# A change to a kernel

A Trainium2 kernel in raw Bass. Each change is traced through the code before it is run; then its result is given, and at the end why.

## The inputs

The reference program's inputs, by name, type and shape:

~~~text
x: float32 [32, 128, 2048]
itok_B_1_7: int32 [32]
itok_B_1_14: int32 [32]
L0_cond_weight: float32 [2048, 2048]
L0_cond_bias: float32 [2048]
L0_cond_lora_a_weights: float32 [8, 16, 2048]
L0_cond_lora_b_weights: float32 [8, 2048, 16]
L0_cond_scaling_factors: float32 [8]
L1_cond_weight: float32 [16, 2048, 2048]
~~~

## The kernel

This version passes the check below. Parts that the changes do not touch are left out, as marked.

~~~python
from contextlib import ExitStack
import concourse.bass as bass
from concourse import mybir
F32 = mybir.dt.float32
F32R = mybir.dt.float32r
I32 = mybir.dt.int32
ALU = mybir.AluOpType
P = 128
NB = 32
T = 16
HT = 8
G = 4
NG = 2
NQ = 8
NA = 8
RANK = 16
NW = 16
C1 = 4
PART = (1, 0, 3, 2)
NU = 8
K = 7
NRAW = 8
NS = 6
NOST = 4
IDS = 5 * NB + 3
STEP = 2048.0
WARM = 12
MM = 0.2267
STEP_US = 48 * MM
LEAD = 13.0
X_ROLE = {"b11": (0, 0), "b12": (0, 1), "b21": (1, 0), "b22": (1, 1)}
W_ROLE = {"a11": (0, 0), "a12": (0, 1), "a21": (1, 0), "a22": (1, 1)}
X_PLAIN = (("x", 0, 0), ("x", 1, 0), ("x", 0, 0), ("t", 0), ("x", 1, 1), ("x", 1, 1), ("t", 1))
X_ADDED = {2: (0, 1), 3: (1, 1), 4: (0, 1), 6: (1, 0)}
X_SAVED = {2: 0, 3: 1}
W_PLAIN = (("w", 0, 0), ("w", 0, 1), ("s", 0), ("s", 1), ("s", 2), ("s", 3), ("w", 1, 1))
UNIT = (1, 0, -1, 0, 1, 0, 1)
SLOT = ({"X": 0, "Y": 1, "Q": 2, "Z": 1}, {"X": 2, "Y": 1, "Q": 0, "Z": 1})
TARGET = ("X", "Y", "Q", "X", "X", "Z", "X")
HOME = {"Y": (0, 0), "Z": (0, 1), "X": (1, 0), "Q": (1, 1)}
MADE_OF = ((1, 0), (1, 1), (0, 0), (0, 1))
MADE_AS = (2, 0, 1, 3)
MADE_FROM = 10.0
MADE_EVERY = 18.0
class Eight:
    t = ("b11", "b21", "b11", "b21", "b12", "b22", "b12", "b22")
    w = ("a11", "a12", "a21", "a22", "a11", "a12", "a21", "a22")
# ... lines 48 to 55 left out
    w_need = ("a11", "a12", "a21", "a22")
    w_done = (("a11", 4), ("a12", 5), ("a21", 6), ("a22", 7))
class Seven:
# ... lines 59 to 65 left out
    last = {0: 1, 1: 5, 3: 4, 2: 6}
    x_need = ("b11", "b12", "b22", "b21")
    x_done = (("b11", 3), ("b12", 4), ("b22", 5), ("b21", 6))
    w_need = ("a21", "a22", "a11", "a12")
    w_done = (("a21", 3), ("a11", 4), ("a12", 5), ("a22", 6))
PLAIN = (0, 1)
FORM = [Eight if q in PLAIN else Seven for q in range(NG * K)]
STEPS = [(q, i) for q in range(NG * K) for i in range(len(FORM[q].t))]
NSTEP = len(STEPS)
BEGIN = [STEPS.index((q, 0)) for q in range(NG * K)]
MADE = [(role, h) for role in FORM[2].w_need for h in range(2)]
def last_step(q, blk):
    return BEGIN[q] + FORM[q].last[blk]
def evicts(s):
    q, i = STEPS[s]
    return FORM[q].blk[i] is not None
# ... lines 82 to 88 left out
        before = [u for u in range(s) if sets[u] == side]
# ... lines 90 to 105 left out
SETS, X_SLOT, X_STEP, PRIOR_EV, PRIOR_X = place_steps()
def place_tiles(needs, dones):
    slots, freed = [dict(zip(needs[0], range(4)))], [{}]
    for q in range(1, NG * K):
        was = dones[q - 1]
        slots.append({role: slots[-1][old] for role, (old, _) in zip(needs[q], was)})
        freed.append({role: (old, BEGIN[q - 1] + i) for role, (old, i) in zip(needs[q], was)})
    return slots, freed
XS, X_FREED = place_tiles([f.x_need for f in FORM], [f.x_done for f in FORM])
WS, W_FREED = place_tiles([f.w_need for f in FORM], [f.w_done for f in FORM])
# ... lines 116 to 143 left out
def cost_of(b):
    if b[0] == "S":
        return (12 if b[4] == 0 else 6) * MM
    return {"W": 12 * MM, "LA": 2.1, "LB": 0.24}[b[0]]
def program(nc, xt, x1, a0, w0, w1, bt, bias, ids, scal, eye, out):
    blocks = plan_blocks()
    at = {b: n for n, b in enumerate(blocks)}
# ... lines 151 to 155 left out
    end1 = te[at["W", NSTEP - 1, 3]]
    def t_of(s):
        if s < 0:
            return s * STEP_US
        return ts[at["W", s, 0]] if s < NSTEP else end1 + (s - NSTEP) * STEP_US
    def ev_key(s, ot):
        return te[at["W", s, ot if s == NSTEP - 1 else 3]] + 0.4 + 0.1 * ot
    def made_key(p):
        return MADE_FROM + MADE_EVERY * p
    def s_slot(b):
        return (3 * b[3] + b[4]) % NS
    def yadd_key(q, ot):
        key = te[at["LB", q, ot]] + 0.3
        if q == 0 and ot >= HT:
            key = max(key, end1 + (7.4 if ot < 12 else 17.0) + 0.2 * ot)
        return key
    def first_free(n):
        if n < 4:
            return max(s for s in range(NSTEP) if X_SLOT[s] == n // 2)
        return max(w for w in range(2 * NSTEP) if w % 3 == n - 4) // 2
    splits = []
    for s, (q, i) in enumerate(STEPS):
        for h in range(2):
            key = t_of(s) + (24 * h - 48) * MM + (3.2 if FORM[q] is Seven and (i, h) == (4, 0) else 0.25)
            splits.append((key - (6.0 if s == 0 else 0.0), "W", (s, h)))
        if X_STEP[s] == s:
            for c in range(2):
                splits.append((t_of(s - 1) + 0.2 + 1.6 * c - (6.0 if s == 0 else 0.0), "T", (s, c)))
    weights = [b for b in blocks if b[0] == "S"]
    for n, b in enumerate(weights):
        if n >= NS:
# ... lines 187 to 191 left out
        key = end1 + 0.2 + 1.5 * (n - 2) if 2 <= n < NS else free + 0.2
# ... lines 193 to 215 left out
    splits.sort(key=lambda t: (t[0], t[1], t[2]))
    number = {(kind, *index): n for n, (_, kind, index) in enumerate(splits)}
    split_key = {(kind, *index): key for key, kind, index in splits}
    def lo_key(*what):
        return split_key[what] + 1.2
    loads = []
    for q in range(NG * K):
        n = q % K
        for role in X_ROLE:
            for c in range(2):
                if q == 0:
                    key = -30.0 + {"b11": 1.5, "b21": 6.0, "b12": 16.0, "b22": 18.0}[role] + 1.2 * c
                else:
                    key = lo_key("T", X_FREED[q][role][1], c) + 1.5
                loads.append((key, "x", (q, role, c)))
                if n in X_SAVED:
                    loads.append((key + 22.0, "xsave", (q, role, c)))
        for role in W_ROLE:
            for h in range(2):
                if q == 0:
                    key = -30.0 + {"a11": 1.0, "a12": 4.0, "a21": 10.0, "a22": 13.0}[role] + 1.2 * h
                else:
                    key = lo_key("W", W_FREED[q][role][1], h) + 1.5
                loads.append((key, "w", (q, role, h)))
    for p in range(8):
        for i in range(4):
            loads.append((made_key(p) - 12.0 + 0.1 * i, "made", (p, i)))
        for i, after in ((1, 3.0), (0, 6.0), (2, 9.0), (3, 12.0)):
            loads.append((made_key(p) + after, "keep", (p, i)))
    tile_no = [None] * NRAW
    free_at = []
    for role in ("a21", "a11", "a12", "a22"):
# ... lines 248 to 254 left out
    for key, kind, index in splits:
        if kind not in ("S", "BS"):
            continue
        what = (kind, *index)
# ... lines 259 to 261 left out
        raw_fill[what] = fills[k]
        loads.append((free_at[k], "raw", what))
        raw_user[k], free_at[k] = what, key + 1.5
    adds, sums = [], []
    for q in range(NG * K):
        n, s0 = q % K, BEGIN[q]
        for role in ("a11", "a22"):
            for h in range(2):
                if UNIT[n]:
                    if q == 0:
                        key = {"a11": -28.0, "a22": 0.0}[role] + 4.0 * h
                    else:
                        key = lo_key("W", W_FREED[q][role][1], h) + 11.0
                    adds.append((key, "unit", (q, role, h)))
        if n in X_ADDED:
            for role in X_ROLE:
                for c in range(2):
                    adds.append((lo_key("T", X_FREED[q][role][1], c) + 10.5, "acc", (q, role, c)))
        if FORM[q] is Eight:
            continue
        for h in range(2):
            adds.append((t_of(s0 - 2 + h) + 0.3, "s1", (q, h)))
            adds.append((t_of(s0 + h) + 0.3, "s2", (q, h)))
            adds.append((t_of(s0 + 2) + 0.3 + 2.5 * h, "s4", (q, h)))
            adds.append((t_of(s0 + 3) + 0.3 + 2.5 * h, "s3", (q, h)))
        for c in range(2):
            sums.append((t_of(s0 - 1) + 6.0 + 0.1 * c, "t3", (q, c)))
            sums.append((t_of(s0 - 1) + 8.3 if c == 0 else t_of(s0) + 6.5, "t2", (q, c)))
            sums.append((t_of(s0) + 8.0 + 0.1 * c, "t4", (q, c)))
            sums.append((t_of(s0 + 1) + 8.0 + 0.1 * c, "t1", (q, c)))
# ... lines 292 to 299 left out
                for name, (q, i) in (("z", z_at[blk]), ("w", w_at[blk])):
                    sums.append((t_of(BEGIN[q] + i) + 8.3 + 0.1 * oh, name, (g, blk, oh)))
    for p in range(8):
        for i, kind in enumerate(("m1", "m2", "m3", "m4")):
            adds.append((made_key(p) + 3.0 * i, kind, (p,)))
    for key, kind, index in splits:
        if kind == "S" and index[2] // 2 == PART[index[1]]:
            adds.append((key - 1.0, "eye", index))
    adds.sort(key=lambda t: (t[0], t[1], t[2]))
    pool_no, count = {}, 0
    for _, kind, index in adds:
        if kind != "acc":
            count += 1
            pool_no[(kind, *index)] = count
    sums.sort()
# ... lines 315 to 324 left out
    def out_no(q, kc, b):
        return (q * C1 + kc) * G + b
# ... lines 327 to 366 left out
    loads.sort(key=lambda t: (t[0], t[1], t[2]))
    with ExitStack() as ctx:
        def sem(name):
            return ctx.enter_context(nc.semaphore(name))
        def sb(name, shape, dt=F32, where=ctx):
            return where.enter_context(nc.sbuf_tensor(name, shape, dt))
# ... lines 373 to 375 left out
        sorted_f = sb("sorted_f", [P, NB])
# ... lines 377 to 381 left out
            acc = sb("acc", [P, 3, 4, 2048], where=one)
            xb = sb("xb", [P, 4, 2, 1024], where=one)
            wb = sb("wb", [P, 4, 2, 1024], where=one)
            tx = sb("tx", [P, 2, 2, 2048], F32R, where=one)
# ... lines 386 to 397 left out
        wide = first[0:NB, 0:P]
# ... lines 399 to 407 left out
        below, put, ones = (first[0:NB, c:c + NB] for c in (812, 844, 876))
        rank, odd_i = first[0:NB, 908:909], first[0:NB, 912:912 + NB + 1].bitcast(I32)
        pick = acc[:, 1, 2, 0:NB * NA].rearrange("p (b a) -> p b a", a=NA)
        bank = [ctx.enter_context(nc.psum_tensor(f"acc{i}", [P, 512], F32)) for i in range(8)]
        acca = bank[7]
        s_ids = sem("s_ids")
        s_eye = sem("s_eye")
        s_const = sem("s_const")
# ... lines 416 to 418 left out
        s_put = sem("s_put")
        s_order = sem("s_order")
        s_mask = sem("s_mask")
        s_xb = [[sem(f"s_xb{i}_{c}") for c in range(2)] for i in range(4)]
        s_xa = [[sem(f"s_xa{i}_{c}") for c in range(2)] for i in range(4)]
        s_xv = [[sem(f"s_xv{i}_{c}") for c in range(2)] for i in range(4)]
        s_wb = [[sem(f"s_wb{i}_{c}") for c in range(2)] for i in range(4)]
        s_ml = [[sem(f"s_ml{i}_{c}") for c in range(4)] for i in range(2)]
        s_mv = [[sem(f"s_mv{i}_{c}") for c in range(4)] for i in range(2)]
        s_y0 = [[sem(f"s_y0_{i}_{c}") for c in range(4)] for i in range(3)]
        s_pool = sem("s_pool")
# ... lines 430 to 432 left out
        s_mm = sem("s_mm")
# ... lines 434 to 440 left out
        s_ya = sem("s_ya")
        s_ev1 = sem("s_ev1")
        s_out = [sem(f"s_out{i}") for i in range(NOST)]
        w_sums = nc.dram_tensor("w_sums", (4, 2, 2, 2, P, 1024), F32).ap()
        x_sums = nc.dram_tensor("x_sums", (NG, 2, 2, 2, 2, P, 1024), F32).ap()
        y0 = nc.dram_tensor("y0", (NB, 2, P, 1024), F32).ap()
        added_no, saved_no = {}, {}
        added, kept = [0] * 4, [0] * 4
        for q in range(NG * K):
            for role in X_ROLE:
                k = XS[q][role]
                if q % K in X_ADDED:
                    added[k] += 16
# ... lines 454 to 457 left out
        def x_tile(q, role, c):
            return xb[:, XS[q][role], c, :]
        def w_tile(q, role, h):
            return wb[:, WS[q][role], h, :]
        def x_ready(eng, q, role, c):
            if (q, role) in added_no:
                eng.wait_ge(s_xa[XS[q][role]][c], added_no[q, role])
            else:
                eng.wait_ge(s_xb[XS[q][role]][c], 16 * (q + 1))
        def x_saved(eng, q, role, c):
            if (q, role) in saved_no:
                eng.wait_ge(s_xv[XS[q][role]][c], saved_no[q, role])
        def w_loaded(eng, q, role, h):
            eng.wait_ge(s_wb[WS[q][role]][h], 16 * (q + 1))
        def w_ready(eng, q, role, h):
            if ("unit", q, role, h) in pool_no:
                eng.wait_ge(s_pool, pool_no["unit", q, role, h])
            else:
                w_loaded(eng, q, role, h)
        def ev_done(eng, s, ot):
            eng.wait_ge(s_copy if (s, ot) in by_copy else s_ev, ev_no[s, ot])
        def blk_view(slot, blk):
            return acc[:, slot, blk, :].rearrange("p (b m) -> p b m", b=G)
        def tile_view(slot, blk, ot):
            return blk_view(slot, blk)[:, :, P * ot:P * ot + P]
        def made_tile(p, i):
            c = (4 * (p % 2) + i) * 1024
            return acc[:, 2].rearrange("p k n -> p (k n)")[:, c:c + 1024]
        def made_loaded(eng, p, i):
            eng.wait_ge(s_ml[p % 2][i], 16 * (p // 2 + 1))
        def made_kept(eng, p, i):
            eng.wait_ge(s_mv[p % 2][i], 16 * (p // 2 + 1))
        def bank_at(s, ot):
            return bank[4 * SETS[s] + ot]
        def by_batch(t):
            return t[:].rearrange("p (b n) -> p b n", b=G)
        def lb_bank(q, ot):
            if ot < 8:
                return ot % 4
            return 4 + (ot % 4 if q else ot % 3)
        def la_bank(q):
            return bank[7] if q else bank[3]
        def acca_of(q, b):
            return la_bank(q)[32 * b:32 * b + 32, P * b:P * b + P]
        def s_bank(kc, b):
            return bank[4 * (kc % 2) + b]
        def x_half(q, kh, b):
            return ystage[:, 1, b, :] if (q, kh) == (0, 1) else xst[:, b, :]
        def load_order(eng, what, q):
            top = (NB, NW, NA, 2)[what]
            lo, hi = (G * q, G * q + G) if what < 3 else (q, q + 1)
            _, values = nc.values_load_multi_w_load_instructions(
                order_i[0:1, what, lo:hi], engines=[eng.engine], min_val=0, max_val=top - 1)
            return values
        def load_flags(eng, what, top):
            _, values = nc.values_load_multi_w_load_instructions(
                order_i[0:1, what, 0:NQ], engines=[eng.engine], min_val=0, max_val=top)
            return values
# ... lines 516 to 535 left out
        for n, (key, kind, index) in enumerate(splits):
            scalar_tasks.append((key, "hi", n, index))
            vector_tasks.append((key + 1.2, "lo", n, index))
        for key, s, ot in fast:
            scalar_tasks.append((key, "ev", 0, (s, ot)))
        for key, s, ot in slow:
            vector_tasks.append((key, "ev", 0, (s, ot)))
        for key, kind, index in sums:
# ... lines 544 to 554 left out
        scalar_tasks.sort(key=lambda t: (t[0], t[2], t[1], t[3]))
        vector_tasks.sort(key=lambda t: (t[0], t[2], t[1], t[3]))
        before_ev = {}
        for n, (_, what, _, index) in enumerate(vector_tasks):
# ... lines 559 to 568 left out
        def _(eng):
            registers = {}
            def order(what, q):
                if (what, q) not in registers:
                    registers.pop((what, q - 3), None)
                    registers[what, q] = load_order(eng, what, q)
                return registers[what, q]
            def load_x(q, role, c):
# ... lines 577 to 586 left out
                else:
# ... lines 588 to 590 left out
                    src = x_sums[g, i, k, j, c]
                eng.dma_start(x_tile(q, role, c), src).then_inc(s_xb[slot][c], 16)
            def save_x(q, role, c):
                k, j = X_ROLE[role]
                x_ready(eng, q, role, c)
                eng.dma_start(x_sums[q // K, X_SAVED[q % K], k, j, c], x_tile(q, role, c))\
                    .then_inc(s_xv[XS[q][role]][c], 16)
            def load_w(q, role, h):
                n = q % K
                if q:
                    eng.wait_ge(s_lo, number["W", W_FREED[q][role][1], h] + 1)
                o, k = W_ROLE[role]
                what = W_PLAIN[n]
                if what[0] == "w":
                    src = w0[2 * what[1] + o, 2 * what[2] + k, h]
                else:
                    if q < K:
                        made_kept(eng, MADE.index((role, h)), MADE_AS.index(what[1]))
                    src = w_sums[what[1], o, k, h]
                eng.dma_start(w_tile(q, role, h), src).then_inc(s_wb[WS[q][role]][h], 16)
            def load_made(p, i):
                role, h = MADE[p]
                o, k = W_ROLE[role]
                if p >= 2:
                    made_kept(eng, p - 2, i)
                    eng.wait_ge(s_pool, pool_no["m4", p - 2])
                big_o, big_k = MADE_OF[i]
                eng.dma_start(made_tile(p, i), w0[2 * big_o + o, 2 * big_k + k, h]).then_inc(s_ml[p % 2][i], 16)
            def keep_made(p, i):
                role, h = MADE[p]
                o, k = W_ROLE[role]
                eng.wait_ge(s_pool, pool_no[("m2", "m1", "m3", "m4")[i], p])
                eng.dma_start(w_sums[MADE_AS[i], o, k, h], made_tile(p, i)).then_inc(s_mv[p % 2][i], 16)
            def store_y0(g, name, blk):
                slot, (big_o, big_j) = SLOT[g][name], HOME[name]
                o, j = blk // 2, blk % 2
                if name == "Q":
                    for oh in range(2):
                        eng.wait_ge(s_sum, sum_no["w", g, blk, oh])
                else:
                    s = last_step(K * g + {"Y": 1, "Z": 5, "X": 6}[name], blk)
                    for ot in range(4):
                        ev_done(eng, s, ot)
                b0 = 16 * g + 4 * (2 * big_j + j)
                dst = y0[b0:b0 + G, big_o, :, 512 * o:512 * o + 512].rearrange("b p n -> p b n")
                eng.dma_start(dst, blk_view(slot, blk)).then_inc(s_y0[slot][blk], 16)
            def y0_stored(slot, blks=range(4)):
                for blk in blks:
                    eng.wait_ge(s_y0[slot][blk], 64 if slot == 1 else 32)
            def load_raw(what):
# ... lines 641 to 651 left out
                cond = {"cond": order(3, q)[0], "cond_hint": False} if j == 2 else {}
                eng.dma_start(raw[:, k, :], src, **cond).then_inc(s_raw[k], 16)
            eng.dma_start(ids_i, ids).then_inc(s_ids, 16)
            eng.dma_start(eye_s[:], eye).then_inc(s_eye, 16)
            ordered = False
            for key, kind, index in loads:
                if kind in ("raw", "la", "xs", "y") and not ordered:
                    ordered = True
                    eng.wait_ge(s_order, 4)
                if kind == "x":
                    if index[:2] != (0, "b11"):
# ... lines 663 to 684 left out
                elif kind == "xs":
# ... lines 686 to 692 left out
                    src = xt[bass.ds(order(0, q)[b], 1), kh].rearrange("a p n -> (a p) n")
                    eng.dma_start(x_half(q, kh, b), src).then_inc(s_xs[kh], 16)
                elif kind == "y":
                    q, half, part, b = index
# ... lines 697 to 702 left out
                    elif b == 0:
                        if part == 0:
                            eng.wait_ge(s_mm, at["LA", 0, 1] + 1)
                        y0_stored(2, (2 * part, 2 * part + 1))
                    done = s_ys[2 if part == 1 else half]
                    src = y0[bass.ds(order(0, q)[b], 1), half].rearrange("a p n -> (a p) n")
                    eng.dma_start(ystage[:, half, b, cols], src[:, cols]).then_inc(done, 16)
                elif kind == "out":
                    q, kc, b = index
# ... lines 712 to 722 left out
        def _(eng):
# ... lines 724 to 726 left out
            def beside(eng, s):
                if s in before_ev:
                    eng.wait_ge(*before_ev[s])
                eng.wait_ge(s_mm, at["W", s, 3] + 1)
            for key, kind, index in adds:
                if kind == "acc":
                    q, role, c = index
# ... lines 734 to 736 left out
                    eng.dma_start(x_tile(q, role, c), x1[q // K, 2 * big_k + k, 2 * big_j + j, c],
                                  accum_op=ALU.add).then_inc(s_xa[XS[q][role]][c], 16)
                    continue
                if kind == "unit":
                    q, role, h = index
                    w_loaded(eng, q, role, h)
                    v = w_tile(q, role, h).rearrange("p (s n) -> p s n", s=2)[:, :, 256 * h:256 * h + P]
                    ins = eng.tensor_tensor(v, v, eye_s[:], ALU.add if UNIT[q % K] > 0 else ALU.subtract)
                elif kind == "s1":
                    q, h = index
                    beside(eng, BEGIN[q] - 3 + h)
                    w_loaded(eng, q, "a21", h)
                    w_ready(eng, q, "a22", h)
                    a21, a22 = w_tile(q, "a21", h), w_tile(q, "a22", h)
                    ins = eng.tensor_tensor(a21, a21, a22, ALU.add)
                elif kind == "s2":
                    q, h = index
                    beside(eng, BEGIN[q] - 1 + h)
                    eng.wait_ge(s_lo, number["W", BEGIN[q], h] + 1)
                    eng.wait_ge(s_pool, pool_no["s1", q, h])
                    s1, a11 = w_tile(q, "a21", h), w_tile(q, "a11", h)
                    ins = eng.tensor_tensor(a11, s1, a11, ALU.subtract)
                elif kind == "s4":
                    q, h = index
                    beside(eng, BEGIN[q] + 1)
                    eng.wait_ge(s_lo, number["W", BEGIN[q] + 1, h] + 1)
                    eng.wait_ge(s_pool, pool_no["s2", q, h])
                    s2, a12 = w_tile(q, "a11", h), w_tile(q, "a12", h)
                    ins = eng.tensor_tensor(a12, a12, s2, ALU.subtract)
                elif kind == "s3":
                    q, h = index
                    beside(eng, BEGIN[q] + 2)
                    eng.wait_ge(s_lo, number["W", BEGIN[q] + 2, h] + 1)
                    eng.wait_ge(s_pool, pool_no["s4", q, h])
                    s2, a22 = w_tile(q, "a11", h), w_tile(q, "a22", h)
                    ins = eng.tensor_tensor(s2, a22, s2, ALU.subtract)
                elif kind in ("m1", "m2", "m3", "m4"):
                    p, = index
                    a21, a22, a11, a12 = (made_tile(p, i) for i in range(4))
                    if kind == "m1":
                        made_loaded(eng, p, 0)
                        made_loaded(eng, p, 1)
                        ins = eng.tensor_tensor(a22, a21, a22, ALU.subtract)
                    elif kind == "m2":
                        made_loaded(eng, p, 2)
                        eng.wait_ge(s_pool, pool_no["m1", p])
                        ins = eng.tensor_tensor(a21, a11, a21, ALU.add)
                    elif kind == "m3":
                        eng.wait_ge(s_pool, pool_no["m2", p])
                        ins = eng.tensor_tensor(a11, a11, a22, ALU.add)
                    else:
                        made_loaded(eng, p, 3)
                        eng.wait_ge(s_pool, pool_no["m3", p])
                        ins = eng.tensor_tensor(a12, a11, a12, ALU.subtract)
                else:
                    q, kc, u, j = index
                    what = ("S", q, kc, u, j)
                    eng.wait_ge(s_raw[raw_of[what]], raw_fill[what])
                    t, c = raw[:, raw_of[what], :], 2 * u % 4
                    for s2 in range(2):
                        v = t[:, 512 * s2 + P * (c + s2):512 * s2 + P * (c + s2) + P]
                        ins = eng.tensor_tensor(v, v, eye_s[:, 0], ALU.add)
                ins.then_inc(s_pool, 1)
        @block.scalar
        def _(eng):
            for c in range(2):
                eng.dma_start(x_tile(0, "b11", c), x1[0, 0, 0, c]).then_inc(s_xb[0][c], 16)
            eng.wait_ge(s_ones, 1)
            eng.copy(tiny[:, 1:2], tiny[:, 0:1])
            for key, what, n, index in scalar_tasks:
                if what == "ev1":
                    q, kc, b = index
                    if n >= NOST:
                        eng.wait_ge(s_out[n % NOST], 16 * (n // NOST))
                    eng.wait_ge(s_mm, at["S", q, kc, NU - 1, max(0, b - 1)] + 1)
                    eng.copy(ost[:, n % NOST, :], s_bank(kc, b)[:]).then_inc(s_ev1, 1)
                    continue
                if what == "ev":
# ... lines 815 to 819 left out
                        eng.wait_ge(s_y0[slot][blk], 16)
                    elif k == 2:
                        for p in (6, 7):
                            for i in range(4):
                                made_kept(eng, p, i)
                    eng.wait_ge(s_mm, at["W", s, ot] + 1)
                    eng.copy(tile_view(slot, blk, ot), by_batch(bank_at(s, ot))).then_inc(s_copy, 1)
                    continue
                kind = splits[n][1]
                if kind == "W":
# ... lines 830 to 833 left out
                    else:
                        eng.wait_ge(s_pool, pool_no[("s2", "s1", "s3", "s4")[i - 2], q, h])
                    tile = 2 * s + h - 3
                    if tile >= 0:
                        eng.wait_ge(s_mm, at["W", tile // 2, 2 * (tile % 2) + 1] + 1)
                elif kind == "T":
                    s, c = index
# ... lines 841 to 843 left out
                    else:
                        eng.wait_ge(s_sum, sum_no[{2: "t2", 3: "t1", 4: "t3", 6: "t4"}[i], q, c])
                    if PRIOR_X[s] is not None:
                        eng.wait_ge(s_mm, at["W", PRIOR_X[s], 3] + 1)
                elif kind == "Y":
                    q, half, b, part = index
                    last_ot = HT * half + (3 if part == 0 else 7)
                    eng.wait_ge(s_ya, T * q + last_ot + 1)
                    if q:
                        eng.wait_ge(s_mm, at["S", q - 1, C1 - 1, 7 if half else 3, 2] + 1)
                    elif half:
                        for blk in range(4):
# ... lines 856 to 873 left out
                else:
# ... lines 875 to 881 left out
                    if m >= 0:
                        eng.wait_ge(s_mm, at[weights[m + 1] if j == 1 else weights[m]] + 1)
                    else:
                        eng.wait_ge(s_mm, at["W", first_free(m + NS), 3] + 1)
                src, hi, _ = split_views(kind, index)
                eng.copy(hi, src).then_inc(s_hi, 1)
        @block.vector
        def _(eng):
# ... lines 890 to 894 left out
            eng.scalar_tensor_tensor(out=base, in0=row_f, scalar=float(NB), in1=index_row,
                                     op0=ALU.mult, op1=ALU.add).then_inc(s_key, 1)
            eng.wait_ge(s_count, 1)
            before, after = (acca[0:NB, c:c + NB + 1] for c in (0, NB + 1))
# ... lines 899 to 902 left out
            eng.scalar_tensor_tensor(out=pair, in0=odd_i, scalar=STEP, in1=after,
                                     op0=ALU.mult, op1=ALU.add).then_inc(s_key, 1)
            eng.wait_ge(s_key, 6)
            eng.scalar_tensor_tensor(out=key_t, in0=pair, scalar=STEP, in1=base,
                                     op0=ALU.min, op1=ALU.subtract).then_inc(s_key, 1)
            eng.wait_ge(s_key, 7)
            eng.tensor_scalar(below, key_t[:, 0:NB], key_t[:, NB:NB + 1], 0.0, ALU.is_gt, ALU.add, accum_out=rank)\
                .then_inc(s_key, 1)
            eng.wait_ge(s_key, 8)
            eng.tensor_scalar(put, places, rank[:, 0:1], None, ALU.is_equal).then_inc(s_key, 1)
            eng.tensor_copy(wide, id7_col.to_broadcast([NB, P])).then_inc(s_key, 1)
            for key, what, n, index in vector_tasks:
                if what == "order":
                    eng.wait_ge(s_put, 1)
                    eng.tensor_copy(order_i[:, 0:2, :].rearrange("p k b -> p (k b)"), acca[0:1, 128:128 + 2 * NB])\
                        .then_inc(s_order, 1)
                    eng.wait_ge(s_put, 2)
                    eng.tensor_copy(sorted_f[:], bank[6][:, 0:NB]).then_inc(s_order, 1)
                    eng.wait_ge(s_order, 2)
                    eng.tensor_copy(order_i[:, 2, :], sorted_f[0:1]).then_inc(s_order, 1)
                    quads = order_i[:, 1, :].rearrange("p (q b) -> p q b", b=G)
                    eng.tensor_tensor(order_i[:, 3, 0:NQ], quads[:, :, 2], quads[:, :, 3], ALU.not_equal)\
                        .then_inc(s_order, 1)
                    continue
                if what == "mask":
# ... lines 928 to 934 left out
                    eng.wait_ge(s_mask, 2)
                    eng.tensor_reduce(mask[:], pick, mybir.AxisListType.X, ALU.add).then_inc(s_mask, 1)
                    eng.wait_ge(s_mask, 3)
                    continue
                if what in ("t1", "t2", "t3", "t4"):
# ... lines 940 to 946 left out
                    elif what == "t2":
                        eng.wait_ge(s_lo, number["T", BEGIN[q], c] + 1)
                        eng.wait_ge(s_sum, sum_no["t3", q, c])
                        x_saved(eng, q, "b11", c)
                        ins = eng.tensor_tensor(b11, b11, b12, ALU.add)
                    elif what == "t4":
                        eng.wait_ge(s_lo, number["T", BEGIN[q] + 1, c] + 1)
                        eng.wait_ge(s_sum, sum_no["t2", q, c])
                        x_saved(eng, q, "b21", c)
                        ins = eng.tensor_tensor(b21, b21, b11, ALU.subtract)
# ... lines 957 to 1008 left out
                if what == "ev":
# ... lines 1010 to 1028 left out
                    else:
                        ev_done(eng, BEGIN[q] + {1: 0, 4: 3, 5: 2}[i], ot)
                    eng.wait_ge(s_mm, at["W", s, ot] + 1)
                    got = by_batch(bank_at(s, ot))
                    if k == 5 and opens:
# ... lines 1034 to 1043 left out
                if kind == "BS":
                    _, two = index[1:]
                    src = raw[0:2 * RANK, raw_of[(kind,) + index], :]
                    eng.tensor_tensor(bs[64:96, two, :], src, bs[0:32, two, :], ALU.subtract).then_inc(s_lo, 1)
                    continue
                src, hi, lo = split_views(kind, index)
                eng.tensor_tensor(lo, src, hi, ALU.subtract).then_inc(s_lo, 1)
        @block.tensor
        def _(eng):
# ... lines 1053 to 1058 left out
            ins.then_inc(s_count, 1)
            eng.wait_ge(s_hi, 1)
            for i in range(WARM):
                eng.matmul(bank[0][:], tx[:, 0, 0, 0:P], tx[:, 0, 0, 0:512], start=True, stop=True)
            for blk in blocks:
                if blk[0] == "W":
                    _, s, ot = blk
                    if blk == ("W", 0, 1):
                        eng.wait_ge(s_key, 9)
                        eng.matmul(acca[0:1, 128:128 + NB], index_col, put, start=True, stop=True)
                        eng.matmul(acca[0:1, 128 + NB:128 + 2 * NB], id14_col, put, start=True, stop=True)\
                            .then_inc(s_put, 1)
                        eng.wait_ge(s_key, 10)
                        eng.matmul(bank[6][:, 0:NB], wide, put, start=True, stop=True).then_inc(s_put, 1)
                    if blk == ("W", 1, 2):
                        eng.wait_ge(s_order, 2)
                    if blk == ("W", NSTEP - 8, 0):
                        eng.wait_ge(s_order, 4)
                        differ = load_flags(eng, 3, 1)
                    q, i = STEPS[s]
# ... lines 1079 to 1090 left out
                    for kt in range(4):
# ... lines 1092 to 1096 left out
                        ins = eng.matmul(dst, wl, xh, start=False, stop=(kt == 3), skip_group_check=True)
                    ins.then_inc(s_mm, 1)
                elif blk[0] == "LA":
                    _, q, kh = blk
# ... lines 1101 to 1181 left out
def kernel(x, itok_B_1_7, itok_B_1_14, L0_cond_weight, L0_cond_bias, L0_cond_lora_a_weights,
# ... lines 1183 to 1188 left out
    at = np.arange(NB)
# ... lines 1190 to 1198 left out
    arrays = {
# ... lines 1200 to 1207 left out
        "ids": c(np.hstack([np.tile(id14, (NB, 1)), id14[:, None], np.tile(at, (NB, 1)), at[:, None],
                            np.asarray(itok_B_1_7)[:, None], at[:, None] < at, STEP * (at[:, None] > at),
                            np.tile(places, (NB, 1))]).astype(np.int32)),
        "scal": c(np.broadcast_to(np.concatenate([np.asarray(L0_cond_scaling_factors), np.arange(NA)])
                                  .astype(np.float32), (P, 2 * NA))),
        "eye": np.tile(np.eye(P, dtype=np.float32), (1, 2)),
    }
    nc = bacc.Bacc("TRN2", target_bir_lowering=False, num_devices=1, dynamic_dma_scratch_size=1024)
    aps = {name: nc.dram_tensor(name, a.shape, mybir.dt.from_np(a.dtype), kind="ExternalInput").ap()
           for name, a in arrays.items()}
    o = nc.dram_tensor("out", (NB, P, T * P), F32, kind="ExternalOutput").ap()
# ... lines 1219 to 1222 left out
~~~

## The check

Each version is built for the chip and then run in the instruction-level simulator with its race detector on. The run must end, and the outputs must be finite and agree with the reference within bounds. A version can fail by a data race, a semaphore race, a deadlock, NaN or inf, wrong values, a read of memory that it has not written, or a refusal by the build. The simulator fills memory that was never written with NaN and refuses most reads of bytes that still belong to an earlier tile.

## Change 1, to the kernel above

~~~diff
--- before.py
+++ after.py
@@ -33,15 +33,16 @@
 X_PLAIN = (("x", 0, 0), ("x", 1, 0), ("x", 0, 0), ("t", 0), ("x", 1, 1), ("x", 1, 1), ("t", 1))
 X_ADDED = {2: (0, 1), 3: (1, 1), 4: (0, 1), 6: (1, 0)}
 X_SAVED = {2: 0, 3: 1}
-W_PLAIN = (("w", 0, 0), ("w", 0, 1), ("s", 0), ("s", 1), ("s", 2), ("s", 3), ("w", 1, 1))
+W_PLAIN = (("w", 0, 0), ("w", 0, 1), ("s", 0), ("s", 0), ("w", 0, 0), ("s", 0), ("w", 1, 1))
+W_ADDED = {3: ("w", 0, 0), 4: ("w", 1, 0), 5: ("s", 1)}
 UNIT = (1, 0, -1, 0, 1, 0, 1)
 SLOT = ({"X": 0, "Y": 1, "Q": 2, "Z": 1}, {"X": 2, "Y": 1, "Q": 0, "Z": 1})
 TARGET = ("X", "Y", "Q", "X", "X", "Z", "X")
 HOME = {"Y": (0, 0), "Z": (0, 1), "X": (1, 0), "Q": (1, 1)}
 MADE_OF = ((1, 0), (1, 1), (0, 0), (0, 1))
-MADE_AS = (2, 0, 1, 3)
+MADE_AS = {0: 0, 2: 1}
 MADE_FROM = 10.0
-MADE_EVERY = 18.0
+MADE_EVERY = 16.5
 class Eight:
     t = ("b11", "b21", "b11", "b21", "b12", "b22", "b12", "b22")
     w = ("a11", "a12", "a21", "a22", "a11", "a12", "a21", "a22")
@@ -66,9 +67,9 @@
     last = {0: 1, 1: 5, 3: 4, 2: 6}
     x_need = ("b11", "b12", "b22", "b21")
     x_done = (("b11", 3), ("b12", 4), ("b22", 5), ("b21", 6))
-    w_need = ("a21", "a22", "a11", "a12")
+    w_need = ("a11", "a21", "a22", "a12")
     w_done = (("a21", 3), ("a11", 4), ("a12", 5), ("a22", 6))
-PLAIN = (0, 1)
+PLAIN = (0,)
 FORM = [Eight if q in PLAIN else Seven for q in range(NG * K)]
 STEPS = [(q, i) for q in range(NG * K) for i in range(len(FORM[q].t))]
 NSTEP = len(STEPS)
@@ -173,14 +174,16 @@
         if n < 4:
             return max(s for s in range(NSTEP) if X_SLOT[s] == n // 2)
         return max(w for w in range(2 * NSTEP) if w % 3 == n - 4) // 2
+    def begins(s):
+        return -6.0 if s == 0 else 4.5 if s == 2 and FORM[0] is Seven else 0.0
     splits = []
     for s, (q, i) in enumerate(STEPS):
         for h in range(2):
             key = t_of(s) + (24 * h - 48) * MM + (3.2 if FORM[q] is Seven and (i, h) == (4, 0) else 0.25)
-            splits.append((key - (6.0 if s == 0 else 0.0), "W", (s, h)))
+            splits.append((key + begins(s), "W", (s, h)))
         if X_STEP[s] == s:
             for c in range(2):
-                splits.append((t_of(s - 1) + 0.2 + 1.6 * c - (6.0 if s == 0 else 0.0), "T", (s, c)))
+                splits.append((t_of(s - 1) + 0.2 + 1.6 * c + begins(s), "T", (s, c)))
     weights = [b for b in blocks if b[0] == "S"]
     for n, b in enumerate(weights):
         if n >= NS:
@@ -224,7 +227,10 @@
         for role in X_ROLE:
             for c in range(2):
                 if q == 0:
-                    key = -30.0 + {"b11": 1.5, "b21": 6.0, "b12": 16.0, "b22": 18.0}[role] + 1.2 * c
+                    at_first = {"b11": 1.5, "b21": 6.0, "b12": 16.0, "b22": 18.0}
+                    if FORM[0] is Seven:
+                        at_first = {"b11": 1.5, "b21": 6.0, "b12": 14.0, "b22": 12.0}
+                    key = -30.0 + at_first[role] + 1.2 * c
                 else:
                     key = lo_key("T", X_FREED[q][role][1], c) + 1.5
                 loads.append((key, "x", (q, role, c)))
@@ -233,15 +239,17 @@
         for role in W_ROLE:
             for h in range(2):
                 if q == 0:
-                    key = -30.0 + {"a11": 1.0, "a12": 4.0, "a21": 10.0, "a22": 13.0}[role] + 1.2 * h
+                    key = -30.0 + {"a11": 1.0, "a12": 4.0, "a21": 10.0, "a22": 11.0}[role] + 1.2 * h
+                    if FORM[0] is Eight and role == "a22":
+                        key += 2.0
                 else:
                     key = lo_key("W", W_FREED[q][role][1], h) + 1.5
                 loads.append((key, "w", (q, role, h)))
     for p in range(8):
         for i in range(4):
             loads.append((made_key(p) - 12.0 + 0.1 * i, "made", (p, i)))
-        for i, after in ((1, 3.0), (0, 6.0), (2, 9.0), (3, 12.0)):
-            loads.append((made_key(p) + after, "keep", (p, i)))
+        for i in MADE_AS:
+            loads.append((made_key(p) + 3.5 + 2.0 * i, "keep", (p, i)))
     tile_no = [None] * NRAW
     free_at = []
     for role in ("a21", "a11", "a12", "a22"):
@@ -269,10 +277,14 @@
             for h in range(2):
                 if UNIT[n]:
                     if q == 0:
-                        key = {"a11": -28.0, "a22": 0.0}[role] + 4.0 * h
-                    else:
-                        key = lo_key("W", W_FREED[q][role][1], h) + 11.0
+                        key = {"a11": -28.0, "a22": 10.0 if FORM[0] is Seven else 0.0}[role] + 4.0 * h
+                    else:
+                        key = lo_key("W", W_FREED[q][role][1], h) + (19.5 if n in W_ADDED else 11.0)
                     adds.append((key, "unit", (q, role, h)))
+        if n in W_ADDED:
+            for role in W_ROLE:
+                for h in range(2):
+                    adds.append((lo_key("W", W_FREED[q][role][1], h) + 9.5, "wacc", (q, role, h)))
         if n in X_ADDED:
             for role in X_ROLE:
                 for c in range(2):
@@ -280,11 +292,21 @@
         if FORM[q] is Eight:
             continue
         for h in range(2):
-            adds.append((t_of(s0 - 2 + h) + 0.3, "s1", (q, h)))
-            adds.append((t_of(s0 + h) + 0.3, "s2", (q, h)))
+            if q == 0:
+                adds.append((11.0 + 4.0 * h, "s1", (q, h)))
+                adds.append((16.0 + 3.0 * h, "s2", (q, h)))
+            else:
+                adds.append((t_of(s0 - 2 + h + (n in W_ADDED)) + 0.3, "s1", (q, h)))
+                adds.append((t_of(s0 + h) + 0.4, "s2", (q, h)))
             adds.append((t_of(s0 + 2) + 0.3 + 2.5 * h, "s4", (q, h)))
             adds.append((t_of(s0 + 3) + 0.3 + 2.5 * h, "s3", (q, h)))
         for c in range(2):
+            if q == 0:
+                sums.append((t_of(1) + 0.5 + 1.5 * c, "t3", (q, c)))
+                sums.append((t_of(1) + 1.0 + 1.5 * c, "t2", (q, c)))
+                sums.append((t_of(1) + 8.0 + 0.1 * c, "t4", (q, c)))
+                sums.append((t_of(1) + 9.0 + 0.1 * c, "t1", (q, c)))
+                continue
             sums.append((t_of(s0 - 1) + 6.0 + 0.1 * c, "t3", (q, c)))
             sums.append((t_of(s0 - 1) + 8.3 if c == 0 else t_of(s0) + 6.5, "t2", (q, c)))
             sums.append((t_of(s0) + 8.0 + 0.1 * c, "t4", (q, c)))
@@ -300,15 +322,15 @@
                 for name, (q, i) in (("z", z_at[blk]), ("w", w_at[blk])):
                     sums.append((t_of(BEGIN[q] + i) + 8.3 + 0.1 * oh, name, (g, blk, oh)))
     for p in range(8):
-        for i, kind in enumerate(("m1", "m2", "m3", "m4")):
-            adds.append((made_key(p) + 3.0 * i, kind, (p,)))
+        for i, kind in enumerate(("m1", "m2")):
+            adds.append((made_key(p) + 4.0 * i, kind, (p,)))
     for key, kind, index in splits:
         if kind == "S" and index[2] // 2 == PART[index[1]]:
             adds.append((key - 1.0, "eye", index))
     adds.sort(key=lambda t: (t[0], t[1], t[2]))
     pool_no, count = {}, 0
     for _, kind, index in adds:
-        if kind != "acc":
+        if kind not in ("acc", "wacc"):
             count += 1
             pool_no[(kind, *index)] = count
     sums.sort()
@@ -409,7 +431,8 @@
         rank, odd_i = first[0:NB, 908:909], first[0:NB, 912:912 + NB + 1].bitcast(I32)
         pick = acc[:, 1, 2, 0:NB * NA].rearrange("p (b a) -> p b a", a=NA)
         bank = [ctx.enter_context(nc.psum_tensor(f"acc{i}", [P, 512], F32)) for i in range(8)]
-        acca = bank[7]
+        spare = 4 * (1 - SETS[0])
+        acca, order_at = bank[spare + 3], bank[spare + 2]
         s_ids = sem("s_ids")
         s_eye = sem("s_eye")
         s_const = sem("s_const")
@@ -423,6 +446,7 @@
         s_xa = [[sem(f"s_xa{i}_{c}") for c in range(2)] for i in range(4)]
         s_xv = [[sem(f"s_xv{i}_{c}") for c in range(2)] for i in range(4)]
         s_wb = [[sem(f"s_wb{i}_{c}") for c in range(2)] for i in range(4)]
+        s_wa = [[sem(f"s_wa{i}_{c}") for c in range(2)] for i in range(4)]
         s_ml = [[sem(f"s_ml{i}_{c}") for c in range(4)] for i in range(2)]
         s_mv = [[sem(f"s_mv{i}_{c}") for c in range(4)] for i in range(2)]
         s_y0 = [[sem(f"s_y0_{i}_{c}") for c in range(4)] for i in range(3)]
@@ -441,12 +465,16 @@
         s_ya = sem("s_ya")
         s_ev1 = sem("s_ev1")
         s_out = [sem(f"s_out{i}") for i in range(NOST)]
-        w_sums = nc.dram_tensor("w_sums", (4, 2, 2, 2, P, 1024), F32).ap()
+        w_sums = nc.dram_tensor("w_sums", (2, 2, 2, 2, P, 1024), F32).ap()
         x_sums = nc.dram_tensor("x_sums", (NG, 2, 2, 2, 2, P, 1024), F32).ap()
         y0 = nc.dram_tensor("y0", (NB, 2, P, 1024), F32).ap()
-        added_no, saved_no = {}, {}
-        added, kept = [0] * 4, [0] * 4
+        added_no, saved_no, summed_no = {}, {}, {}
+        added, kept, summed = [0] * 4, [0] * 4, [0] * 4
         for q in range(NG * K):
+            for role in W_ROLE:
+                if q % K in W_ADDED:
+                    summed[WS[q][role]] += 16
+                    summed_no[q, role] = summed[WS[q][role]]
             for role in X_ROLE:
                 k = XS[q][role]
                 if q % K in X_ADDED:
@@ -468,7 +496,10 @@
             if (q, role) in saved_no:
                 eng.wait_ge(s_xv[XS[q][role]][c], saved_no[q, role])
         def w_loaded(eng, q, role, h):
-            eng.wait_ge(s_wb[WS[q][role]][h], 16 * (q + 1))
+            if (q, role) in summed_no:
+                eng.wait_ge(s_wa[WS[q][role]][h], summed_no[q, role])
+            else:
+                eng.wait_ge(s_wb[WS[q][role]][h], 16 * (q + 1))
         def w_ready(eng, q, role, h):
             if ("unit", q, role, h) in pool_no:
                 eng.wait_ge(s_pool, pool_no["unit", q, role, h])
@@ -487,6 +518,13 @@
             eng.wait_ge(s_ml[p % 2][i], 16 * (p // 2 + 1))
         def made_kept(eng, p, i):
             eng.wait_ge(s_mv[p % 2][i], 16 * (p // 2 + 1))
+        def w_source(eng, q, what, role, h):
+            o, k = W_ROLE[role]
+            if what[0] == "w":
+                return w0[2 * what[1] + o, 2 * what[2] + k, h]
+            if q < K:
+                made_kept(eng, MADE.index((role, h)), 2 * what[1])
+            return w_sums[what[1], o, k, h]
         def bank_at(s, ot):
             return bank[4 * SETS[s] + ot]
         def by_batch(t):
@@ -596,30 +634,24 @@
                 eng.dma_start(x_sums[q // K, X_SAVED[q % K], k, j, c], x_tile(q, role, c))\
                     .then_inc(s_xv[XS[q][role]][c], 16)
             def load_w(q, role, h):
-                n = q % K
                 if q:
                     eng.wait_ge(s_lo, number["W", W_FREED[q][role][1], h] + 1)
-                o, k = W_ROLE[role]
-                what = W_PLAIN[n]
-                if what[0] == "w":
-                    src = w0[2 * what[1] + o, 2 * what[2] + k, h]
-                else:
-                    if q < K:
-                        made_kept(eng, MADE.index((role, h)), MADE_AS.index(what[1]))
-                    src = w_sums[what[1], o, k, h]
+                src = w_source(eng, q, W_PLAIN[q % K], role, h)
                 eng.dma_start(w_tile(q, role, h), src).then_inc(s_wb[WS[q][role]][h], 16)
             def load_made(p, i):
                 role, h = MADE[p]
                 o, k = W_ROLE[role]
                 if p >= 2:
-                    made_kept(eng, p - 2, i)
-                    eng.wait_ge(s_pool, pool_no["m4", p - 2])
+                    if i in MADE_AS:
+                        made_kept(eng, p - 2, i)
+                    else:
+                        eng.wait_ge(s_pool, pool_no[("m1", "m2")[i // 2], p - 2])
                 big_o, big_k = MADE_OF[i]
                 eng.dma_start(made_tile(p, i), w0[2 * big_o + o, 2 * big_k + k, h]).then_inc(s_ml[p % 2][i], 16)
             def keep_made(p, i):
                 role, h = MADE[p]
                 o, k = W_ROLE[role]
-                eng.wait_ge(s_pool, pool_no[("m2", "m1", "m3", "m4")[i], p])
+                eng.wait_ge(s_pool, pool_no[("m1", "m2")[i // 2], p])
                 eng.dma_start(w_sums[MADE_AS[i], o, k, h], made_tile(p, i)).then_inc(s_mv[p % 2][i], 16)
             def store_y0(g, name, blk):
                 slot, (big_o, big_j) = SLOT[g][name], HOME[name]
@@ -727,7 +759,8 @@
             def beside(eng, s):
                 if s in before_ev:
                     eng.wait_ge(*before_ev[s])
-                eng.wait_ge(s_mm, at["W", s, 3] + 1)
+                if s >= 0:
+                    eng.wait_ge(s_mm, at["W", s, 3] + 1)
             for key, kind, index in adds:
                 if kind == "acc":
                     q, role, c = index
@@ -737,6 +770,12 @@
                     eng.dma_start(x_tile(q, role, c), x1[q // K, 2 * big_k + k, 2 * big_j + j, c],
                                   accum_op=ALU.add).then_inc(s_xa[XS[q][role]][c], 16)
                     continue
+                if kind == "wacc":
+                    q, role, h = index
+                    src = w_source(eng, q, W_ADDED[q % K], role, h)
+                    eng.wait_ge(s_wb[WS[q][role]][h], 16 * (q + 1))
+                    eng.dma_start(w_tile(q, role, h), src, accum_op=ALU.add).then_inc(s_wa[WS[q][role]][h], 16)
+                    continue
                 if kind == "unit":
                     q, role, h = index
                     w_loaded(eng, q, role, h)
@@ -744,14 +783,15 @@
                     ins = eng.tensor_tensor(v, v, eye_s[:], ALU.add if UNIT[q % K] > 0 else ALU.subtract)
                 elif kind == "s1":
                     q, h = index
-                    beside(eng, BEGIN[q] - 3 + h)
+                    beside(eng, BEGIN[q] - 3 + h + (q % K in W_ADDED))
                     w_loaded(eng, q, "a21", h)
                     w_ready(eng, q, "a22", h)
                     a21, a22 = w_tile(q, "a21", h), w_tile(q, "a22", h)
                     ins = eng.tensor_tensor(a21, a21, a22, ALU.add)
                 elif kind == "s2":
                     q, h = index
-                    beside(eng, BEGIN[q] - 1 + h)
+                    if q:
+                        beside(eng, BEGIN[q] - 1 + h)
                     eng.wait_ge(s_lo, number["W", BEGIN[q], h] + 1)
                     eng.wait_ge(s_pool, pool_no["s1", q, h])
                     s1, a11 = w_tile(q, "a21", h), w_tile(q, "a11", h)
@@ -770,24 +810,12 @@
                     eng.wait_ge(s_pool, pool_no["s4", q, h])
                     s2, a22 = w_tile(q, "a11", h), w_tile(q, "a22", h)
                     ins = eng.tensor_tensor(s2, a22, s2, ALU.subtract)
-                elif kind in ("m1", "m2", "m3", "m4"):
+                elif kind in ("m1", "m2"):
                     p, = index
-                    a21, a22, a11, a12 = (made_tile(p, i) for i in range(4))
-                    if kind == "m1":
-                        made_loaded(eng, p, 0)
-                        made_loaded(eng, p, 1)
-                        ins = eng.tensor_tensor(a22, a21, a22, ALU.subtract)
-                    elif kind == "m2":
-                        made_loaded(eng, p, 2)
-                        eng.wait_ge(s_pool, pool_no["m1", p])
-                        ins = eng.tensor_tensor(a21, a11, a21, ALU.add)
-                    elif kind == "m3":
-                        eng.wait_ge(s_pool, pool_no["m2", p])
-                        ins = eng.tensor_tensor(a11, a11, a22, ALU.add)
-                    else:
-                        made_loaded(eng, p, 3)
-                        eng.wait_ge(s_pool, pool_no["m3", p])
-                        ins = eng.tensor_tensor(a12, a11, a12, ALU.subtract)
+                    i = 0 if kind == "m1" else 2
+                    made_loaded(eng, p, i)
+                    made_loaded(eng, p, i + 1)
+                    ins = eng.tensor_tensor(made_tile(p, i), made_tile(p, i), made_tile(p, i + 1), ALU.subtract)
                 else:
                     q, kc, u, j = index
                     what = ("S", q, kc, u, j)
@@ -820,7 +848,7 @@
                         eng.wait_ge(s_y0[slot][blk], 16)
                     elif k == 2:
                         for p in (6, 7):
-                            for i in range(4):
+                            for i in MADE_AS:
                                 made_kept(eng, p, i)
                     eng.wait_ge(s_mm, at["W", s, ot] + 1)
                     eng.copy(tile_view(slot, blk, ot), by_batch(bank_at(s, ot))).then_inc(s_copy, 1)
@@ -917,7 +945,7 @@
                     eng.tensor_copy(order_i[:, 0:2, :].rearrange("p k b -> p (k b)"), acca[0:1, 128:128 + 2 * NB])\
                         .then_inc(s_order, 1)
                     eng.wait_ge(s_put, 2)
-                    eng.tensor_copy(sorted_f[:], bank[6][:, 0:NB]).then_inc(s_order, 1)
+                    eng.tensor_copy(sorted_f[:], order_at[:, 0:NB]).then_inc(s_order, 1)
                     eng.wait_ge(s_order, 2)
                     eng.tensor_copy(order_i[:, 2, :], sorted_f[0:1]).then_inc(s_order, 1)
                     quads = order_i[:, 1, :].rearrange("p (q b) -> p q b", b=G)
@@ -1059,7 +1087,7 @@
             ins.then_inc(s_count, 1)
             eng.wait_ge(s_hi, 1)
             for i in range(WARM):
-                eng.matmul(bank[0][:], tx[:, 0, 0, 0:P], tx[:, 0, 0, 0:512], start=True, stop=True)
+                eng.matmul(bank_at(0, 0)[:], tx[:, X_SLOT[0], 0, 0:P], tx[:, X_SLOT[0], 0, 0:512], start=True, stop=True)
             for blk in blocks:
                 if blk[0] == "W":
                     _, s, ot = blk
@@ -1069,7 +1097,7 @@
                         eng.matmul(acca[0:1, 128 + NB:128 + 2 * NB], id14_col, put, start=True, stop=True)\
                             .then_inc(s_put, 1)
                         eng.wait_ge(s_key, 10)
-                        eng.matmul(bank[6][:, 0:NB], wide, put, start=True, stop=True).then_inc(s_put, 1)
+                        eng.matmul(order_at[:, 0:NB], wide, put, start=True, stop=True).then_inc(s_put, 1)
                     if blk == ("W", 1, 2):
                         eng.wait_ge(s_order, 2)
                     if blk == ("W", NSTEP - 8, 0):
~~~

### Trace

1. The diff in order.
   - Tables: `W_PLAIN`, new `W_ADDED`; `MADE_AS` becomes `{0: 0, 2: 1}`; `MADE_EVERY` 16.5.
   - `Seven.w_need` becomes `("a11", "a21", "a22", "a12")`; `PLAIN = (0,)`, so q=1 is now `Seven`.
   - `begins(s)` in the split keys; first-load keys for a `Seven` q=0; two keeps per p.
   - `unit` keys (+19.5 for `W_ADDED`, else +11.0); new `wacc` entries; `s1`/`s2` keys; `t1`..`t4` keys for q=0; only `m1`, `m2` remain.
   - `acca`, `order_at` chosen by `SETS[0]`; `s_wa` semaphores; `w_sums` shrinks to 2; `summed_no`, `w_loaded`, `w_source`.
   - `load_w`, `load_made`, `keep_made`, `beside`, `wacc`, `s1`, `s2`, `m1`/`m2` bodies; Scalar waits on kept tiles; warm matmuls use `bank_at(0, 0)` and `X_SLOT[0]`.

2. Are the weight sums still the same? Old `m1`..`m4` give s0 = W10-W11, s1 = W00+W10-W11, s2 = W00+W10, s3 = W00+W10-W11-W01. New `m1` gives tile 0 = W10-W11 and `m2` gives tile 2 = W00-W01. Then n=3 is s0+W00, n=4 is W00+W10, n=5 is s0+s1 = W10-W11+W00-W01. All equal the old forms, and `2 * what[1]` maps 0 to tile 0 and 1 to tile 2. The values agree.

3. Are the made tiles recycled safely? For p=2, tiles 0 and 2 wait `made_kept(eng, p - 2, i)`; tiles 1 and 3 wait `("m1", "m2")[i // 2]` of p=0, their only reader. Keep 0 at +3.5 follows m1 at 0; keep 2 at +7.5 follows m2 at +4. At p=7 the keeps are at 129.0 and 133.0. Scalar's eviction with `k == 2` waits for both kept tiles of p=6 and 7, and each keep follows the subtraction that read its neighbour. This is ordered.

4. Does the accumulating DMA have an owner on both sides? The Trainium skill's DMA page warns that an accumulate reads and later writes its destination with nothing holding the bytes. Here `eng.wait_ge(s_wb[WS[q][role]][h], 16 * (q + 1))` awaits the base load in full. Consumers wait `s_wa` at `summed_no`, counting 16 per use of that slot. The next load of the slot waits `s_lo` of the last split of the old tile, which follows those consumers. For q=5 the source `("s", 1)` waits `made_kept`; q=12 follows on the same engine. GpSimd is the issuer that may accumulate. No race shows here.

5. `spare` gives banks 7 and 6 if `SETS[0]` is 0, banks 3 and 2 if 1, away from the warm bank either way. `place_steps` is left out, so which one applies is not shown. The warm read needs the first T split's hi; its key at s=0 is about 0.05 below the W split's if t_of(0) is 0, consistent with `s_hi >= 1`. Nothing printed breaks.

6. The new `w_need` order changes slots. `place_tiles` zips `needs[q]` with `dones[q - 1]`. After a `Seven` the done list is (a21,3), (a11,4), (a12,5), (a22,6). So a11 takes a21's slot, a21 takes a11's, a22 takes a12's (step 5), and a12 takes a22's (step 6). Before, a22 took a11's slot, freed at step 4. The new a22 is therefore available one step later. Does the GpSimd order still suit it?

7. Take q=2: n=2, `UNIT[2]` = -1, and 2 is not in `W_ADDED`. `BEGIN[1]` = 8 and `BEGIN[2]` = s0 = 15. `W_FREED[2]["a22"]` = ("a12", 8+5 = 13), and 13 is s0-2.
   - Split W(13,0) key: t_of(13) - 48·0.2267 + 0.25 = t_of(13) - 10.63. The +3.2 case is only i=4, and `begins(13)` is 0.
   - `lo_key` adds 1.2: t_of(13) - 9.43.
   - `unit` (2, a22, 0) adds 11.0: t_of(13) + 1.57.
   - `s1` (2, 0): `t_of(s0 - 2 + h + (n in W_ADDED)) + 0.3` = t_of(13) + 0.30.
   Both use the same t_of(13), so the plan's block times cancel. `adds.sort` puts `s1` (2,0) ahead of `unit` (2, a22, 0).

8. What does that `s1` wait for? `w_ready(eng, q, "a22", h)` finds `("unit", 2, "a22", 0)` in `pool_no` and runs `eng.wait_ge(s_pool, pool_no["unit", q, role, h])`. `pool_no` numbers the sorted `adds`, so that number exceeds the number of this `s1` itself. `s_pool` rises only through `ins.then_inc(s_pool, 1)` at the end of this same GpSimd loop, one per entry in order. Could something else meet the wait? Every printed increment of `s_pool` is that line. GpSimd therefore waits for an instruction queued behind it on its own stream; the Trainium skill gives the GpSimd queue as strict FIFO, and the wait precedes the issue of the later one in any case.

9. Did the old order avoid this? For a `Seven` after a `Seven`, a22 was freed at prior step 4, s0-3: t_of(s0-3) - 10.88 + 3.45 + 1.2 + 11.0 = t_of(s0-3) + 4.77, below t_of(s0-2) + 0.3, since a step lasts about 10.88. The unit came first. The slot reorder moved it past `s1`.

10. The remaining trips. q=4 is in `W_ADDED`: unit at t_of(s0-2) + 10.07, `s1` at t_of(s0-1) + 0.3, so the unit is first by about 1.1. q=1 has `UNIT` 0 and waits only for the load, whose key is far earlier. q=6, 7, 9 and 13 have units, are not added, and repeat the inversion of q=2. The extra shift was given only to `W_ADDED`.

11. Weighing: steps 2 to 4 close; step 5 leaves hidden set choices open. Step 8 is certain on every schedule that honours the printed sort, and it strikes at q=2. Without `s1` there is no `s2`, Scalar's split for q=2 step 2 never passes its `s_pool` wait, and the matmuls stop. The forecast is a hang.

Verdict before the run: it deadlocks (chance of passing: 3 in 100).

### Result

The version deadlocked.

~~~text
DeadlockException: Deadlock detected!
simulate(): machine quiescent with 7 timeline(s) still parked — deadlock:
  Core 0: PL waits for an instruction of its own.
  Core 0: PL is stuck at I-9998 (TensorTensor, kernel.py:790): s_pool (Sem177) is 30 and must be >= 32. PL I-9998 (TensorTensor, kernel.py:790) would add 1, but PL is stuck at it; 313 more instructions would add to it.
  Core 0: ACT is stuck at I-11512 (EventSemaphore, just before kernel.py:915): s_xa3_0 (Sem123) is 0 and must be >= 16. PL I-10013 (DMACopy, kernel.py:770) would add 16, but comes 8 instructions after I-9998, where PL is stuck; 7 more instructions would add to it.
  Core 0: SP is stuck at I-254 (DMACopy, kernel.py:634): s_xa2_0 (Sem121) is 0 and must be >= 16. PL I-10000 (DMACopy, kernel.py:770) would add 16, but comes 1 instruction after I-9998, where PL is stuck; 7 more instructions would add to it.
  Core 0: DVE is stuck at I-15988 (TensorTensor, kernel.py:974): s_xa2_0 (Sem121) is 0 and must be >= 16. PL I-10000 (DMACopy, kernel.py:770) would add 16, but comes 1 instruction after I-9998, where PL is stuck; 7 more instructions would add to it.
  Core 0: PE is stuck at I-21119 (EventSemaphore, just before kernel.py:1123): s_lo (Sem180) is 55 and must be >= 56. DVE I-15994 (TensorTensor, kernel.py:1078) would add 1, but comes 3 instructions after I-15988, where DVE is stuck; 1200 more instructions would add to it.
~~~

## Trying a fix

Step 8 found this fault: PL at I-9998, line 790, needs `s_pool` 32 but has 30. That `s1` would itself supply 31, and `unit` (2, a22, 0), queued behind it, supplies 32. The repair must sort this unit, and those of step 10, before their `s1`; the unit's offset does so without delaying `s1`.

~~~diff
--- before.py
+++ after.py
@@ -280,5 +280,5 @@
                         key = {"a11": -28.0, "a22": 10.0 if FORM[0] is Seven else 0.0}[role] + 4.0 * h
                     else:
-                        key = lo_key("W", W_FREED[q][role][1], h) + (19.5 if n in W_ADDED else 11.0)
+                        key = lo_key("W", W_FREED[q][role][1], h) + (19.5 if n in W_ADDED else 9.5)
                     adds.append((key, "unit", (q, role, h)))
         if n in W_ADDED:
~~~

The unit of a22, half 0, now has key t_of(s0-2) + 0.07, before `s1` at + 0.30; half 1 has + 5.51, a step before its `s1`. The load's key is t_of(s0-2) - 7.93, so the earlier unit needs nothing queued behind it. Counts follow the new sort and no space changes. The remaining risk is a fault past q=2 that the early hang hid, likely in left-out order or set choices. Chance of passing: 72 in 100.

The patched version passed the check.

The run confirms that the cut from 11.0 to 9.5 ends the hang; it was not run on a chip. The fault is cured at the sort, the whole change stays, and no wait is added. Half 0 keeps 0.23 between the two keys; keeping the key of `s1` above its unit's would also put the unit first. "a step before its `s1`" is false: half 1's unit precedes by about 5.67, half a step.

## Why change 1 failed

The deciding rule is in the code. `pool_no` numbers the sorted `adds`, and the one loop that raises `s_pool` follows that order. An entry that waits for a higher number can therefore never finish. Before the change a22 inherited a slot freed one step earlier, at s0-3 (a12's after the `Eight` in front of q=2, a11's after a `Seven`), and that kept each such unit ahead of its `s1`. A chip would hang too (not run): the wait needs a later instruction of its own in-order stream.

The trace in hindsight. Steps 7 and 8 decided it. One number is false. Step 9 has "-10.88 + 3.45 + 1.2 + 11.0 = t_of(s0-3) + 4.77", but the code uses 3.2 in place of 0.25 for `(i, h) == (4, 0)`, so the sum is t_of(s0-3) + 4.52. Its conclusion that the old unit came first stands. Step 5 left the bank choice to the left-out `place_steps`; the patched version leaves that code as it was and passes. Step 11's chain through Scalar's `s_pool` wait was not where Scalar stopped: it parked on s_xa3_0. The inversions at q=6, 7, 9 and 13 in step 10 were not reached in the failing run; the same offset mends them.

To carry over. When a change alters which freed slot a tile inherits in a kernel that sorts one engine's work by estimated keys, recompute the keys of each producer and consumer on that engine and check that no wait names a count its own later instruction supplies.
